# A change to a kernel

A Trainium2 kernel in raw Bass. Each change is traced through the code before it is run; then its result is given, and at the end why.

## The inputs

From the reference program:

~~~python
kernel_name = 'mk_gnn_ffn_d1_gnn_r8_f3a2f8'
~~~

The reference program's inputs, by name, type and shape:

~~~text
x: float32 [6250, 256]
src: int32 [106250]
dst: int32 [106250]
L0_gnn_W_rel: float32 [256, 512]
L0_gnn_b_rel: float32 [512]
L0_gnn_W_root: float32 [256, 512]
L0_gnn_W_ih: float32 [2048, 512]
L0_gnn_W_hh: float32 [2048, 512]
L0_gnn_b_ih: float32 [2048]
L0_gnn_b_hh: float32 [2048]
L0_gnn_W_fc: float32 [512, 256]
L0_gnn_b_fc: float32 [256]
L0_ffn_W_fx: float32 [256, 512]
L0_ffn_b_fx: float32 [512]
L0_ffn_W_x: float32 [256, 512]
L0_ffn_b_x: float32 [512]
L0_ffn_W_slice: float32 [64, 64]
L0_ffn_b_slice: float32 [64]
L0_ffn_W_q: float32 [64, 64]
L0_ffn_W_k: float32 [64, 64]
L0_ffn_W_v: float32 [64, 64]
L0_ffn_W_out: float32 [512, 256]
L0_ffn_b_out: float32 [256]
L0_ffn_temperature: float32 [1, 8, 1, 1]
~~~

## The kernel

This version passes the check below. Parts that the changes do not touch are left out, as marked.

~~~python
from contextlib import ExitStack
import concourse.bass as bass
from concourse import mybir
F32 = mybir.dt.float32
F32R = mybir.dt.float32r
F16 = mybir.dt.float16
I32 = mybir.dt.int32
ALU = mybir.AluOpType
ACT = mybir.ActivationFunctionType
AX = mybir.AxisListType
ds = bass.ds
P = 128
EPS = 1e-5
def build_program(nc, a, out):
    N, C = a["x"].shape
    (E,) = a["src"].shape
    HID = a["W_rel"].shape[1]
    G = a["W_slice"].shape[1]
    D = a["W_slice"].shape[0]
    H = a["temperature"].shape[1]
    HG = H * G
    WN = 125
    NW = N // WN
    NP = NW // 2
    CH = 18
# ... lines 26 to 28 left out
    CAP = CH * P
    ROUNDS = -(-E // CAP)
    GW = 5
    NG = NW // GW
    EP = max(E + CAP, ROUNDS * CAP)
    ER = E // WN
    NOWHERE = 8191
    KT = HID // P
    CT = C // P
    GATES = (0, 2, 3)
# ... lines 39 to 45 left out
    RP = N // P
    LR = 4
    NCH = RP // LR
    REST = N - RP * P
    assert NCH * LR == RP
    with ExitStack() as ctx:
        def sb(name, shape, dt=F32):
            return ctx.enter_context(nc.sbuf_tensor(name, shape, dt))
        def sem(name):
            return ctx.enter_context(nc.semaphore(name))
        def dram(name, shape, dt):
            return nc.dram_tensor(name, shape, dt).ap()
        table = dram("table", [N, 2 * C], F16)
        srcp = dram("srcp", [EP], I32)
        dstp = dram("dstp", [EP], I32)
# ... lines 61 to 65 left out
        w1_h = sb("w1_h", [P, 2 * CT, HID], F32R)
        w1_l = sb("w1_l", [P, 2 * CT, HID], F32R)
# ... lines 68 to 71 left out
        ring = sb("ring", [P, 2, CH, 2 * C], F16)
        oneh = sb("oneh", [P, 2, CH, P], F16)
# ... lines 74 to 83 left out
        xn16 = sb("xn16", [P, 2, 2 * C], F16)
# ... lines 85 to 88 left out
        x2t_h = sb("x2t_h", [P, CT, 2 * P], F32R)
        x2t_l = sb("x2t_l", [P, CT, 2 * P], F32R)
# ... lines 91 to 95 left out
        swt = sb("swt", [P, 2, KT, WN])
        biasx = sb("biasx", [P, HG])
        ident = sb("ident", [P, P])
        ident16 = sb("ident16", [P, P], F16)
        iota = sb("iota", [P, P], F16)
        wbase = sb("wbase", [P, NW + 2])
        rel = sb("rel", [P, 2, CH])
        sidx = sb("sidx", [P, 2, CH], I32)
        didx = sb("didx", [P, 2, CH], I32)
# ... lines 105 to 113 stand in the diff
        stats = sb("stats", [P, 2, LR, 6])
        mv = sb("mv", [P, 2, LR, 2])
        sd = sb("sd", [P, 2, LR])
        rstd = sb("rstd", [P, 2, LR])
        nmr = sb("nmr", [P, 2, LR])
        eps = sb("eps", [P, 1])
        mx8 = sb("mx8", [P, 2 * H])
        sm8 = sb("sm8", [P, 2 * H])
        rs8 = sb("rs8", [P, 2 * H])
        base_i = sb("base_i", [1, NW + 2], I32)
        flag_i = sb("flag_i", [1, 1], I32)
        col = sb("col", [P, 8])
        coli = sb("coli", [P, 1], I32)
        scratch = ring[:, :, :, :].rearrange("p a b c -> p (a b c)").bitcast(F32)
        words = LR * C
        lx = [scratch[:, k * words:(k + 1) * words].rearrange("p (r c) -> p r c", c=C) for k in range(3)]
        ln = [scratch[:, (3 + k) * words:(4 + k) * words].rearrange("p (r c) -> p r c", c=C) for k in range(2)]
# ... lines 131 to 148 stand in the diff
        def carve(parts, n):
            nonlocal at
            at += n
            assert at <= 9216
            return scratch[0:parts, at - n:at]
        wfx = carve(P, CT * HG).rearrange("p (k n) -> p k n", k=CT)
        tks = carve(P, CT * HG).rearrange("p (k n) -> p k n", k=CT)
        wout = carve(D, H * C).rearrange("p (h n) -> p h n", h=H)
        wqkv = carve(D, 3 * D).rearrange("p (k n) -> p k n", k=3)
        bfx, tokens, tokt, qt, kt, vv, att, attt, tmp = (carve(G, HG) for _ in range(9))
        ost = tokens
        flat_swt = swt[:, :, :, :].rearrange("p a b c -> p (a b c)")
        fsw = [raw[:, k * 1024:k * 1024 + 2 * KT * WN] for k in range(3)] + [flat_swt]
# ... lines 162 to 166 left out
        v_h, v_l = (w[:, FB * 1024:(FB + 1) * 1024].rearrange("p (j c) -> p j c", c=C) for w in (wih_hf, wih_lf))
        ps = ctx.enter_context(nc.psum_tensor("ps", [P, 8, 512], F32))
        SUM_A, SUM_B, XA, XX, HA, HB, TOK = 0, 1, 2, 3, 4, 5, 6
        gen_bank = (SUM_A, SUM_B, XA, XX, HA)
        f_bank = (TOK, TOK + 1, HA, HB)
        xx16 = ps[:, XX, :].bitcast(F16).rearrange("p (h q n) -> p h q n", h=2, q=2)
        ld_edges, ld_pads, ld_tab = sem("ld_edges"), sem("ld_pads"), sem("ld_tab")
# ... lines 174 to 180 stand in the diff
        ln_var, ln_sd, ln_rstd, ln_x, ln_hi = (
            sem(n) for n in ("ln_var", "ln_sd", "ln_rstd", "ln_x", "ln_hi"))
        ln_lo = [sem(f"ln_lo{k}") for k in range(2)]
        w1_free, wprep_t, wprep_h, wprep_l, wxt_t, wxt_c, wxs_m, wxs_c, w_ready = (
            sem(n) for n in ("w1_free", "wprep_t", "wprep_h", "wprep_l", "wxt_t", "wxt_c", "wxs_m", "wxs_c", "w_ready"))
        tok_zero = sem("tok_zero")
        gather_go = sem("gather_go")
        gen_idx, gen_rel, gen_hot, gen_mm, gen_zero, gen_high, gen_sum, gen_st = (
            sem(n) for n in ("gen_idx", "gen_rel", "gen_hot", "gen_mm", "gen_zero", "gen_high", "gen_sum", "gen_st"))
        gen_rows = [sem(f"gen_rows{k}") for k in range(3)]
# ... lines 191 to 198 left out
        xn_in, x_in = sem("xn_in"), sem("x_in")
# ... lines 200 to 230 left out
            return (3, NP - 1)
        def last_turns(turn):
            turn(NP - 1, True, True, True, False)
            turn(NP, False, True, True, False)
            turn(NP + 1, False, False, True, False)
        def three(eng, dst, wh, wl, xh, xl, first, last):
# ... lines 237 to 246 stand in the diff
                if k < NCH:
                    src = a["x"][0:RP * P, :].rearrange("(p r) c -> p r c", p=P)[:, k * LR:(k + 1) * LR, :]
# ... lines 249 to 299 stand in the diff
                for idx, t in ((sidx, srcp), (didx, dstp)):
                    sp.dma_start(idx[:, e, :], t[ds(base, CAP)].rearrange("(p j) -> p j", p=P)).then_inc(done, 16)
            with sp.If(general):
                sp.sem_inc(gen_st, 16)
                with sp.Fori(0, NG) as g:
                    with sp.Fori(0, ROUNDS) as r:
                        sp.wait_ge(gen_mm, (g * ROUNDS + r) * GW + 2)
                        load_edges(r * CAP, 0, gen_idx)
                    for i in range(GW):
                        sp.wait_ge(gen_sum, g * GW + i + 2)
                        sp.dma_start(sums[ds((g * GW + i) * WN, WN), :], agg[0:WN, 0, :]).then_inc(gen_st, 16)
                sp.wait_ge(gen_st, 16 * NW + 16)
            def edges(p, e):
# ... lines 313 to 318 left out
                base = sp.value_load(base_i[0:1, ds(w, 1)], min_val=0, max_val=E)
                load_edges(base, e, idx_in[e])
            def turn(t, gather, gnn, ffn, ahead):
                if gather:
                    if not (isinstance(t, int) and t == 0):
                        sp.wait_ge(xt_done, t)
                    for u, v in PARTS:
                        sp.dma_start(xn16[u:v, :, :], pair_rows(table, t, 2 * C)[u:v]).then_inc(xn_in, 16)
                    with sp.If(general):
# ... lines 328 to 338 left out
                    p = t - 1
                    if not (isinstance(p, int) and p == 0):
                        sp.wait_ge(res_st, 32 * p)
                    for u, v in PARTS:
                        sp.dma_start(xin[u:v, :, :], pair_rows(a["x"], p, C)[u:v]).then_inc(x_in, 16)
                if ahead:
# ... lines 345 to 351 stand in the diff
                for n in range(q * MT // 2, (q + 1) * MT // 2):
                    f, g = n // 3, GATES[n % 3]
                    r = g * HID + f * P
                    s = n % (MT // 2)
                    sp.dma_start(raw[:, s * HID:(s + 1) * HID], a["W_ih"][r:r + P, :]).then_inc(ld_wih, 16)
            sp.wait_ge(wprep_t, MT)
            sp.dma_start(raw[:, 0:KT * C].rearrange("p (k n) -> p k n", n=C),
                         a["W_fc"].rearrange("(k p) n -> p k n", p=P)).then_inc(ld_wfc, 16)
            lo, hi = turns(turn)
            with sp.Fori(lo, hi) as t:
# ... lines 362 to 367 left out
            sp.dma_start(wout, a["W_out"].rearrange("(h p) n -> p h n", p=D)).then_inc(ld_att, 16)
            for k, n in enumerate(("W_q", "W_k", "W_v")):
                sp.dma_start(wqkv[:, k, :], a[n]).then_inc(ld_att, 16)
            sp.dma_start(bfx, a["b_fx"].partition_broadcast(G)).then_inc(ld_att, 16)
# ... lines 372 to 387 left out
            with sp.Fori(1, FN) as n:
# ... lines 389 to 392 left out
                sp.wait_ge(f_st[k], 32 * (FN + (k == 0)))
        def after(eng, s, n):
            if not (isinstance(n, int) and n <= 0):
                eng.wait_ge(s, n)
        def valid(x):
            return x.rearrange("p k (e n) -> p (k e) n", n=P)[:, :, 0:WN]
# ... lines 399 to 410 stand in the diff
        def _(pool):
            pool.memset(ident[:, :], 0.0).then_inc(pool_step, 1)
            pool.iota(iota[:, :], [[1, P]], base=0, channel_multiplier=0,
                      allow_small_or_imprecise_dtypes=True).then_inc(consts, 1)
            pool.iota(wbase[:, :], [[WN, NW + 2]], base=0, channel_multiplier=0,
                      allow_small_or_imprecise_dtypes=True).then_inc(consts, 1)
            pool.iota(col[:, 7:8], [[0, 1]], base=0, channel_multiplier=WN,
# ... lines 418 to 420 left out
            pool.iota(sidx[:, 0, :], [[0, CH]], base=0, channel_multiplier=0).then_inc(pads_set, 1)
            pool.iota(didx[:, 0, :], [[0, CH]], base=NOWHERE, channel_multiplier=0).then_inc(pads_set, 1)
            pool.wait_ge(pool_step, 1)
            pool.affine_select(out=ident[:, :], in_=ident[:, :], compare_op=ALU.not_equal, fill=1.0,
                               base=0, pattern=[[-1, P]], channel_multiplier=1).then_inc(consts, 1)
            for x in (at_h, at_l, xt_h, xt_l):
# ... lines 427 to 441 stand in the diff
                pool.indirect_dma_start(ring[:, e, j, :], None, table,
                                        bass.IndirectOffsetOnAxis(ap=sidx[:, e, j:j + 1], axis=0)).then_inc(done, 16)
            with pool.If(general):
                with pool.Fori(0, NG) as g:
                    with pool.Fori(0, ROUNDS) as r:
                        n = g * ROUNDS + r
                        pool.wait_ge(gen_idx, n * 32 + 32)
                        pool.wait_ge(gen_mm, n * GW + 2)
                        pool.sem_inc(gather_go, 1)
                        for j in range(CH):
                            gather(0, j, gen_rows[j % 3])
                pool.wait_ge(gen_mm, NG * ROUNDS * GW + 2)
            def gathers(p):
                for e in range(2):
                    for k, used in enumerate((half_used[e], sum_done[e])):
# ... lines 457 to 459 left out
                        pool.sem_inc(gather_go, 1)
# ... lines 461 to 465 left out
            with pool.Fori(1, NP) as p:
# ... lines 467 to 472 left out
            with pool.Fori(0, FN) as n:
# ... lines 474 to 478 left out
        @block.scalar
        def _(act):
            act.wait_ge(consts, NCONST)
            def ln_dev(k):
                n, rows = (P, LR) if k < NCH else (REST, 1)
                act.wait_ge(ln_var, k + 1)
# ... lines 485 to 490 stand in the diff
                act.wait_ge(ln_rstd, k + 1)
                if k >= 2:
                    act.wait_ge(ln_hi, k - 1)
                    act.wait_ge(ln_lo[q], k // 2)
# ... lines 495 to 506 stand in the diff
            act.activation(wxs_h[:, :, :], sw[:, :, :], ACT.Copy).then_inc(wprep_h, 1)
            for n in range(MT):
                act.wait_ge(wprep_t, n + 1)
                act.activation(wih_h[:, :, n, :], ps[:, XA + n % 2, :].rearrange("p (k m) -> p k m", m=P),
                               ACT.Copy).then_inc(wprep_h, 1)
            act.wait_ge(ld_wfc, 16)
            act.activation(wfc_h[:, :, :], raw[:, 0:KT * C].rearrange("p (k n) -> p k n", n=C), ACT.Copy,
                           scale=0.5).then_inc(wprep_h, 1)
            def split_x(p):
                act.wait_ge(xt_done, p + 1)
                act.activation(valid(at_h[:, :, :]), bank_valid(XA), ACT.Copy).then_inc(xsplit_a, 1)
                for q, x in enumerate((xt_h, xt_l)):
                    for hh in range(CT):
                        act.activation(x[:, hh, :].rearrange("p (e n) -> p e n", n=P)[:, :, 0:WN],
                                       xx16[:, hh, q, :].rearrange("p (e n) -> p e n", n=P)[:, :, 0:WN],
                                       ACT.Copy).then_inc(xsplit_a, 1)
            def dev_x2(p):
                act.wait_ge(var_done, 2 * p + 2)
                act.activation(sd[0:WN, 0, 0:2], mv[0:WN, 0, 0:2, 1], ACT.Sqrt, bias=eps[0:WN, :]).then_inc(sd_done, 1)
            def norm_x2(p):
                act.wait_ge(rstd_done, 2 * p + 2)
                act.wait_ge(res_done, p + 1)
                for e in range(2):
                    act.activation(x2[0:WN, e, :], x2[0:WN, e, :], ACT.Identity,
                                   bias=nmr[0:WN, 0, e:e + 1], scale=rstd[0:WN, 0, e:e + 1]).then_inc(x2_norm, 1)
                act.wait_ge(x2_norm, 2 * p + 2)
                after(act, tok_mm, p)
                act.activation(x2_h[0:WN, :, :], x2[0:WN, :, :], ACT.Copy).then_inc(x2_hi, 1)
            def relu_h(p, q):
# ... lines 536 to 538 left out
                for m in (2 * q, 2 * q + 1):
                    act.activation(hf[:, m, :], ps[:, HA + q, (m % 2) * 256:(m % 2) * 256 + 256], ACT.Relu,
                                   bias=brel[:, m:m + 1]).then_inc(h_act, 1)
                act.wait_ge(h_act, KT * p + 2 * q + 2)
                act.activation(h_h[:, 2 * q:2 * q + 2, :], hf[:, 2 * q:2 * q + 2, :], ACT.Copy).then_inc(h_hi, 1)
            def split_x2t(p):
                act.wait_ge(x2t_mm, p + 1)
                act.activation(valid(x2t_h[:, :, :]), bank_valid(XX), ACT.Copy).then_inc(x2t_hi, 1)
            def gates(p, first, end):
                for n in range(first, end):
# ... lines 549 to 553 left out
                    act.activation(gate[:, g, f, :], ps[:, HA + s // 2, (s % 2) * 256:(s % 2) * 256 + 256], ACT.Tanh,
                                   bias=bgate[:, f, g:g + 1], scale=1.0 if g == 1 else 0.5).then_inc(gate_act, 1)
# ... lines 556 to 558 left out
            def copy_swt(p, e):
                act.wait_ge(swt_mm, 2 * p + e + 1)
                act.activation(swt[:, e, :, :], bank_valid(XA + e), ACT.Copy).then_inc(swt_done, 1)
            def high_hl(p, q):
# ... lines 563 to 565 left out
                act.activation(hl_h[:, 2 * q:2 * q + 2, :], hf[:, 2 * q:2 * q + 2, :], ACT.Copy).then_inc(hl_hi, 1)
            def turn(t, gather, gnn, ffn, ahead):
# ... lines 568 to 587 left out
                if ffn:
# ... lines 589 to 591 left out
                    act.activation(sw_h[0:WN, :, :], sw[0:WN, :, :], ACT.Copy).then_inc(sw_hi, 1)
# ... lines 593 to 602 left out
                if ffn:
# ... lines 604 to 606 left out
                    act.dma_start(swt_d[ds(p, 1)].rearrange("a p n -> p (a n)"),
                                  swt[:, :, :, :].rearrange("p e j n -> p (e j n)")).then_inc(swt_st, 16)
# ... lines 609 to 612 left out
            def f_high(n, k):
                act.wait_ge(f_in[k], 16 * n + 16)
                act.wait_ge(f_mm[k], n + 1)
                act.activation(fsw_h[k], fsw[k], ACT.Copy).then_inc(f_hi[k], 1)
# ... lines 617 to 622 left out
            for b in range(2):
                act.activation(v_h[:, 2 * b:2 * b + 2, :], ps[:, 3 + b, :].rearrange("p (j c) -> p j c", c=C),
                               ACT.Copy).then_inc(att_a, 1)
            with act.Fori(1, FN) as n:
# ... lines 627 to 629 left out
        @block.tensor
        def _(pe):
            pe.wait_ge(consts, NCONST)
            pe.wait_ge(w_ready, 4)
            zeros = at_h[:, :, :].rearrange("p k n -> p (k n)")
            for b in (TOK, TOK + 1):
                pe.matmul(ps[:, b, :], zeros[:, 0:P], zeros, start=True, stop=False).then_inc(tok_zero, 1)
# ... lines 637 to 643 stand in the diff
            last.then_inc(wxt_t, 1)
            pe.wait_ge(wxt_c, 2)
            wx4 = wxt.rearrange("p a b -> p (a b)").rearrange("p (c j n) -> p c j n", c=CT, j=KT)
            for h in (*range(0, H, 2), *range(1, H, 2)):
                u = (h % 2) * D
                if h == 1:
                    pe.wait_ge(pe_step, 1)
                for ct in range(CT):
                    pe.matmul(ps[:, HA + ct, h * G:(h + 1) * G], wx4[u:u + D, ct, h // 2, :], wsl[u:u + D, :],
                              start=True, stop=True)
                last = pe.matmul(ps[:, XA, h * G:(h + 1) * G], bxb[u:u + D, h // 2, :], wsl[u:u + D, :],
                                 start=True, stop=True)
# ... lines 656 to 686 stand in the diff
                if n < 2:
                    pe.wait_ge(wxs_c, 3)
                else:
                    pe.wait_ge(wprep_h, n)
                    pe.wait_ge(wprep_l, n)
                for k in range(KT):
                    last = pe.transpose(ps[:, XA + n % 2, k * P:(k + 1) * P], raw[:, s * HID + k * P:s * HID + (k + 1) * P],
                                        ident[:, :])
                last.then_inc(wprep_t, 1)
            def sums_of(p, e, k):
                if k == 0:
                    pe.wait_ge(hot_done[e], p + 1)
                for q in range(3):
                    pe.wait_ge(rows_in[e][k][q], LAND * p + LAND)
                    for i in LANDS[q]:
                        j = k * HALF + i
                        last = pe.matmul(ps[0:WN, SUM_A + e, :], oneh[:, e, j, 0:WN], ring[:, e, j, :],
                                         start=(j == 0), stop=(j == CH - 1))
# ... lines 705 to 720 left out
            def graph_layer(p):
# ... lines 722 to 724 left out
                for m in range(KT):
                    dst = ps[:, HA + m // 2, (m % 2) * 256:(m % 2) * 256 + 256]
# ... lines 727 to 739 left out
            def logits(p):
                pe.wait_ge(x2t_hi, p + 1)
                pe.wait_ge(x2t_lo, p + 1)
                for e in range(2):
                    for hh in range(CT):
                        dst = ps[0:WN, XA + e, :]
# ... lines 746 to 749 left out
            def cell_gates(p, n0, n1):
# ... lines 751 to 753 left out
                for n in range(n0, n1):
# ... lines 755 to 757 left out
                    dst = ps[:, HA + s // 2, (s % 2) * 256:(s % 2) * 256 + 256]
# ... lines 759 to 763 left out
            def token_sums(p):
# ... lines 765 to 773 left out
                for hh in range(CT):
                    for e in range(2):
                        c = slice(hh * P, (hh + 1) * P)
                        for i, (wx, s) in enumerate(((x2_h, sw_h), (x2_h, sw_l), (x2_l, sw_h))):
                            end = isinstance(p, int) and p == NP - 1 and e == 1 and i == 2
                            last = pe.matmul(ps[:, TOK + hh, :], wx[0:WN, e, c], s[0:WN, e, :], start=False, stop=end,
                                             skip_group_check=not end)
# ... lines 781 to 827 left out
            for k in range(FB):
                pe.sem_inc(f_mm[k], 1)
# ... lines 830 to 847 left out
            pe.matmul(ps[0:D, 4, :], wqkv[:, 1, :], tokt[:, :], start=True, stop=True).then_inc(att_pe, 1)
# ... lines 849 to 890 left out
        def _(dve):
            steps = [0]
            def link(ins):
                steps[0] += 1
                ins.then_inc(dve_step, 1)
                dve.wait_ge(dve_step, steps[0])
            dve.wait_ge(consts, NCONST)
            dve.tensor_copy(ident16[:, :], ident[:, :]).then_inc(w_ready, 1)
            def ln_stats(k):
                n, rows = (P, LR) if k < NCH else (REST, 1)
                q = k % 2
                dve.wait_ge(ln_in[k % 3], 16 * (k // 3 + 1))
                for r in range(rows):
                    steps[0] += 1
                    dve.bn_stats(stats[0:n, q, r, :], lx[k % 3][0:n, r, :]).then_inc(dve_step, 1)
                dve.wait_ge(dve_step, steps[0])
                for r in range(rows):
                    last = dve.bn_aggr(mv[0:n, q, r, :], stats[0:n, q, r, :])
                last.then_inc(ln_var, 1)
            def ln_scale(k):
                n, rows = (P, LR) if k < NCH else (REST, 1)
# ... lines 912 to 914 left out
                dve.scalar_tensor_tensor(out=nmr[0:n, q, 0:rows], in0=mv[0:n, q, 0:rows, 0], scalar=-1.0,
                                         in1=rstd[0:n, q, 0:rows], op0=ALU.mult, op1=ALU.mult).then_inc(ln_rstd, 1)
            def plan_a():
                dve.wait_ge(ld_tab, 32)
                link(dve.tensor_copy(edge_f[0:WN, 0:1], edge_i[0:WN, 0:1]))
                dve.tensor_scalar(pick[0:WN, 0:NW + 1], wbase[0:WN, 0:NW + 1], edge_f[0:WN, 0:1], None,
                                  ALU.is_gt).then_inc(plan_v, 1)
                link(dve.tensor_tensor(edge_le[0:WN, :], edge_i[0:WN, 0:ER], edge_i[0:WN, 1:ER + 1], ALU.is_le))
                dve.tensor_reduce(col[0:WN, 0:1], edge_le[0:WN, :], AX.X, ALU.add).then_inc(plan_v, 1)
            def plan_b():
                dve.wait_ge(plan_pe, 1)
                link(dve.tensor_scalar(col[0:NW + 1, 1:2], ps[0:NW + 1, 0, 0:1], 1.0, 0.0, ALU.subtract, ALU.max))
                dve.tensor_copy(coli[0:NW + 1, :], col[0:NW + 1, 1:2]).then_inc(plan_v, 1)
            def plan_c():
                dve.wait_ge(ld_rows, 16)
                link(dve.tensor_scalar(edge_le[0:NW + 1, :], edge_i[0:NW + 1, 0:ER], col[0:NW + 1, 7:8], None, ALU.is_lt))
                link(dve.tensor_reduce(col[0:NW + 1, 2:3], edge_le[0:NW + 1, :], AX.X, ALU.add))
                dve.scalar_tensor_tensor(out=col[0:NW + 1, 3:4], in0=col[0:NW + 1, 1:2], scalar=float(ER),
                                         in1=col[0:NW + 1, 2:3], op0=ALU.mult, op1=ALU.add).then_inc(plan_v, 1)
            def plan_d():
                dve.wait_ge(plan_pe, 2)
                link(dve.tensor_copy(row[:, 0, 0:NW + 1], ps[0:1, 1, 64:64 + NW + 1]))
                link(dve.tensor_tensor(row[:, 1, 0:NW], row[:, 0, 1:NW + 1], row[:, 0, 0:NW], ALU.subtract))
                link(dve.tensor_reduce(row[:, 2, 0:1], row[:, 1, 0:NW], AX.X, ALU.max))
                link(dve.tensor_scalar(row[:, 2, 1:2], row[:, 2, 0:1], float(CAP), None, ALU.is_gt))
                link(dve.tensor_scalar(row[:, 2, 2:3], ps[0:1, 1, 0:1], float(E), None, ALU.is_lt))
                link(dve.tensor_tensor(row[:, 2, 3:4], row[:, 2, 1:2], row[:, 2, 2:3], ALU.max))
                dve.tensor_copy(flag_i[:, :], row[:, 2, 3:4]).then_inc(plan_done, 1)
                link(dve.tensor_scalar(row[:, 3, 0:NW], row[:, 0, 0:NW], -1.0, float(E), ALU.mult, ALU.add))
# ... lines 944 to 950 stand in the diff
                    link(dve.tensor_tensor(bgate[:, :, g], braw[:, 0, g, :], braw[:, 1, g, :], ALU.add))
                for g in (0, 2):
                    link(dve.tensor_scalar(bgate[:, :, g], bgate[:, :, g], 0.5, None, ALU.mult))
                link(dve.tensor_copy(bxb, bxc.unsqueeze(2).to_broadcast([P, KT, P])))
                dve.wait_ge(wxt_t, 1)
                wx4 = wxt.rearrange("p a b -> p (a b)").rearrange("p (c n) -> p c n", c=CT)
                dve.tensor_copy(wx4, ps[:, XA:XA + 2, :]).then_inc(wxt_c, 2)
            def slice_weights():
                dve.wait_ge(wxs_m, 1)
                for ct in range(CT):
                    dve.tensor_tensor(sw[:, ct, :].rearrange("p (h g) -> p h g", g=G),
                                      ps[:, HA + ct, :].rearrange("p (h g) -> p h g", g=G),
                                      rtemp[:, :].unsqueeze(2).to_broadcast([P, H, G]), ALU.mult).then_inc(wxs_c, 1)
                b3 = biasx[:, :].rearrange("p (h g) -> p h g", g=G)
                link(dve.tensor_tensor(b3, ps[:, XA, :].rearrange("p (h g) -> p h g", g=G),
                                       bsl.unsqueeze(1).to_broadcast([P, H, G]), ALU.add))
                dve.tensor_tensor(b3, b3, rtemp[:, :].unsqueeze(2).to_broadcast([P, H, G]), ALU.mult).then_inc(wxs_c, 1)
                dve.wait_ge(wprep_h, 1)
# ... lines 969 to 996 stand in the diff
                dve.wait_ge(rel_sem, rel_n)
                for j in range(CH):
                    last = dve.tensor_scalar(oneh[:, e, j, 0:WN], iota[:, 0:WN], rel[:, e, j:j + 1], None, ALU.is_equal)
                last.then_inc(hot_sem, 1)
            with dve.If(general):
                dve.sem_inc(gen_sum, 1)
                with dve.Fori(0, NG) as g:
                    with dve.Fori(0, ROUNDS) as r:
                        n = g * ROUNDS + r
                        for i in range(GW):
                            if i == 0:
                                dve.wait_ge(gen_idx, n * 32 + 32)
                            if i != 1:
                                dve.wait_ge(gen_mm, n * GW + max(i + 1, 2))
                            one_hots(i % 2, 0, wbase[:, ds(g * GW + i, 1)], gen_rel, n * GW + i + 1, gen_hot)
                    dve.wait_ge(gen_zero, g + 1)
                    for i, b in enumerate(gen_bank):
                        dve.wait_ge(gen_st, (g * GW + i) * 16 + 16)
                        dve.tensor_copy(agg[0:WN, 1, :], ps[0:WN, b, 0:C]).then_inc(gen_high, 1)
                        dve.wait_ge(gen_high, g * GW + i + 1)
                        dve.tensor_tensor(agg[0:WN, 0, :], agg[0:WN, 1, :], ps[0:WN, b, C:2 * C],
                                          ALU.add).then_inc(gen_sum, 1)
# ... lines 1019 to 1037 left out
            def split_x(p):
                dve.wait_ge(xsplit_a, 5 * p + 1)
                dve.tensor_tensor(valid(at_l[:, :, :]), bank_valid(XA), valid(at_h[:, :, :]).bitcast(F32),
                                  ALU.subtract).then_inc(xsplit_v, 1)
# ... lines 1042 to 1064 left out
            def low_x2(p):
                dve.wait_ge(x2_hi, p + 1)
                after(dve, tok_mm, p)
                dve.tensor_tensor(x2_l[0:WN, :, :], x2[0:WN, :, :], x2_h[0:WN, :, :].bitcast(F32),
                                  ALU.subtract).then_inc(x2_lo, 1)
            def low_h(p, q):
                dve.wait_ge(h_hi, 2 * p + q + 1)
                dve.tensor_tensor(h_l[:, 2 * q:2 * q + 2, :], hf[:, 2 * q:2 * q + 2, :],
                                  h_h[:, 2 * q:2 * q + 2, :].bitcast(F32), ALU.subtract).then_inc(h_lo, 1)
            def low_x2t(p):
                dve.wait_ge(x2t_hi, p + 1)
                dve.tensor_tensor(valid(x2t_l[:, :, :]), bank_valid(XX), valid(x2t_h[:, :, :]).bitcast(F32),
                                  ALU.subtract).then_inc(x2t_lo, 1)
            def heads(x):
                return x[0:WN, :, :].rearrange("p e (h g) -> p (e h) g", g=G)
            def softmax(p):
# ... lines 1081 to 1088 left out
                dve.tensor_tensor(heads(sw), heads(sw), mx8[0:WN, :].unsqueeze(2).to_broadcast([WN, 2 * H, G]),
                                  ALU.subtract).then_inc(lg_sub, 1)
# ... lines 1091 to 1102 left out
            def low_sw(p):
                dve.wait_ge(sw_hi, p + 1)
                after(dve, tok_mm, p)
                dve.tensor_tensor(sw_l[0:WN, :, :], sw[0:WN, :, :], sw_h[0:WN, :, :].bitcast(F32),
                                  ALU.subtract).then_inc(sw_lo, 1)
# ... lines 1108 to 1115 left out
            def low_hl(p, q):
# ... lines 1117 to 1119 left out
                dve.tensor_tensor(hl_l[:, 2 * q:2 * q + 2, :], hf[:, 2 * q:2 * q + 2, :],
                                  hl_h[:, 2 * q:2 * q + 2, :].bitcast(F32), ALU.subtract).then_inc(hl_lo, 1)
            def turn(t, gather, gnn, ffn, ahead):
# ... lines 1123 to 1153 left out
                    cell_o(t - 1, 2)
                    cell_c(t - 1, 3)
                    cell_o(t - 1, 3)
                if gather:
                    add_halves(t, 1)
                if gnn:
# ... lines 1160 to 1165 stand in the diff
                dve.wait_ge(wprep_h, n + 2)
                dve.tensor_tensor(wih_l[:, :, n, :], ps[:, XA + n % 2, :].rearrange("p (k m) -> p k m", m=P),
                                  wih_h[:, :, n, :].bitcast(F32), ALU.subtract).then_inc(wprep_l, 1)
            dve.wait_ge(wprep_h, MT + 2)
            dve.scalar_tensor_tensor(out=wfc_l[:, :, :], in0=raw[:, 0:KT * C].rearrange("p (k n) -> p k n", n=C),
                                     scalar=0.5, in1=wfc_h[:, :, :].bitcast(F32), op0=ALU.mult,
                                     op1=ALU.subtract).then_inc(wprep_l, 1)
            lo, hi = turns(turn)
            with dve.Fori(lo, hi) as t:
                turn(t, True, True, True, True)
            last_turns(turn)
            def f_low(n, k):
                dve.wait_ge(f_hi[k], n + 1)
                dve.tensor_tensor(fsw_l[k], fsw[k], fsw_h[k].bitcast(F32), ALU.subtract).then_inc(f_lo[k], 1)
# ... lines 1180 to 1240 left out
            for k in range(FB):
                dve.sem_inc(f_out[k], 1)
# ... lines 1243 to 1268 left out
~~~

## The check

Each version is built for the chip and then run in the instruction-level simulator with its race detector on. The run must end, and the outputs must be finite and agree with the reference within bounds. A version can fail by a data race, a semaphore race, a deadlock, NaN or inf, wrong values, a read of memory that it has not written, or a refusal by the build. The simulator fills memory that was never written with NaN and refuses most reads of bytes that still belong to an earlier tile.

## Change 1, to the kernel above

~~~diff
--- before.py
+++ after.py
@@ -105,9 +105,11 @@
         ones = sb("ones", [P, 1])
         bfc = sb("bfc", [P, C])
         bout = sb("bout", [P, C])
-        brel = sb("brel", [P, KT])
+        bcols = sb("bcols", [P, 8 * KT])
         bgate = sb("bgate", [P, KT, 3])
-        braw = sb("braw", [P, 2, 3, KT])
+        braw = bcols[:, 0:6 * KT].rearrange("p (q j k) -> p q j k", q=2, j=3)
+        brel = bcols[:, 6 * KT:7 * KT]
+        bxc = bcols[:, 7 * KT:8 * KT]
         temp8 = sb("temp8", [P, H])
         rtemp = sb("rtemp", [P, H])
         extra = sb("extra", [P, 2, C])
@@ -131,18 +133,21 @@
         lt = [scratch[:, (5 + k) * words:(6 + k) * words].bitcast(F16).rearrange("p (r c) -> p r c", c=2 * C)
               for k in range(2)]
         edge_i = scratch[:, 7 * words:7 * words + ER + 1].bitcast(I32)
-        lt.append(scratch[:, 8600:8600 + C].bitcast(F16).rearrange("p (r c) -> p r c", c=2 * C))
+        rest16 = scratch[:, 8600:8600 + C].bitcast(F16).rearrange("p (r c) -> p r c", c=2 * C)
         row = scratch[0:1, 8100:8100 + 5 * (NW + 2)].rearrange("p (k n) -> p k n", k=5)
         pick = scratch[:, 8400:8400 + NW + 2]
         hot_words = oneh[:, :, :, :].rearrange("p a b c -> p (a b c)").bitcast(F32)
         edge_f = hot_words[:, 0:ER + 1]
         edge_le = hot_words[:, 1000:1000 + ER]
         raw = gate[:, :, :, :].rearrange("p a b c -> p (a b c)")
+        lt.append(raw[:, 4 * HID:4 * HID + words].bitcast(F16).rearrange("p (r c) -> p r c", c=2 * C))
+        def lt_of(k):
+            return lt[k % 3] if k < NCH else rest16
         wx_raw = sw[:, :, :]
         wxt = hf[:, :, :]
         wsl = swt[:, :, :, :].rearrange("p a b c -> p (a b c)")[:, 0:G]
         bsl = swt[:, :, :, :].rearrange("p a b c -> p (a b c)")[:, 64:64 + G]
-        bxc = swt[:, :, :, :].rearrange("p a b c -> p (a b c)")[:, 128:128 + KT]
+        brows = swt[:, :, :, :].rearrange("p a b c -> p (a b c)")[0:8 * KT, 768:768 + P]
         bxb = swt[:, :, :, :].rearrange("p a b c -> p (a b c)")[:, 256:256 + KT * P].rearrange(
             "p (k n) -> p k n", n=P)
         at = 0
@@ -174,7 +179,8 @@
         ld_small, ld_w1, ld_wih, ld_wx, ld_wfc = (sem(n) for n in ("ld_small", "ld_w1", "ld_wih", "ld_wx", "ld_wfc"))
         ld_rows = sem("ld_rows")
         ln_in = [sem(f"ln_in{k}") for k in range(3)]
-        ln_out = [sem(f"ln_out{k}") for k in range(2)]
+        ln_last = sem("ln_last")
+        ln_out = [sem(f"ln_out{k}") for k in range(3)]
         consts, dve_step, pe_step, pool_step = (
             sem(n) for n in ("consts", "dve_step", "pe_step", "pool_step"))
         pads_set, plan_v, plan_pe, plan_done = (sem(n) for n in ("pads_set", "plan_v", "plan_pe", "plan_done"))
@@ -237,10 +243,16 @@
             eng.matmul(dst, wh, xh, start=first, stop=False)
             eng.matmul(dst, wh, xl, start=False, stop=False)
             return eng.matmul(dst, wl, xh, start=False, stop=last)
+        def store_chunk(eng, k):
+            eng.wait_ge(ln_hi, k + 1)
+            eng.wait_ge(ln_lo[k % 2], k // 2 + 1)
+            if k < NCH:
+                dst = table[0:RP * P, :].rearrange("(p r) c -> p r c", p=P)[:, k * LR:(k + 1) * LR, :]
+                eng.dma_start(dst, lt_of(k)).then_inc(ln_out[k % 3] if k < NCH - 1 else ln_last, 16)
+            else:
+                eng.dma_start(table[RP * P:N, :], lt_of(k)[0:REST, 0, :]).then_inc(ln_last, 16)
         @block.sync
         def _(sp):
-            sp.dma_start(srcp[0:E].rearrange("(a b) -> a b", b=ER), a["src"].rearrange("(a b) -> a b", b=ER)).then_inc(ld_edges, 16)
-            sp.dma_start(dstp[0:E].rearrange("(a b) -> a b", b=ER), a["dst"].rearrange("(a b) -> a b", b=ER)).then_inc(ld_edges, 16)
             def load_chunk(k):
                 if k >= 3:
                     sp.wait_ge(ln_x, LR * (k - 2))
@@ -249,51 +261,16 @@
                     sp.dma_start(lx[k % 3], src).then_inc(ln_in[k % 3], 16)
                 else:
                     sp.dma_start(lx[k % 3][0:REST, 0, :], a["x"][RP * P:N, :]).then_inc(ln_in[k % 3], 16)
-            def store_chunk(k):
-                sp.wait_ge(ln_hi, k + 1)
-                sp.wait_ge(ln_lo[k % 2], k // 2 + 1)
-                if k < NCH:
-                    dst = table[0:RP * P, :].rearrange("(p r) c -> p r c", p=P)[:, k * LR:(k + 1) * LR, :]
-                    sp.dma_start(dst, lt[k % 2]).then_inc(ln_out[k % 2], 16)
-                else:
-                    sp.dma_start(table[RP * P:N, :], lt[2][0:REST, 0, :]).then_inc(ln_out[k % 2], 16)
             load_chunk(0)
+            sp.dma_start(dstp[0:E].rearrange("(a b) -> a b", b=ER), a["dst"].rearrange("(a b) -> a b", b=ER)).then_inc(ld_edges, 16)
             load_chunk(1)
             load_chunk(2)
-            with nc.allow_non_contiguous_dma(reason="bias vectors go down the partitions once"):
-                sp.dma_start(brel[:, :], a["b_rel"].rearrange("(k p) -> p k", p=P)).then_inc(ld_small, 16)
-                for j, g in enumerate(GATES):
-                    for q, b in enumerate(("b_ih", "b_hh")):
-                        v = a[b][g * HID:(g + 1) * HID].rearrange("(k p) -> p k", p=P)
-                        sp.dma_start(braw[:, q, j, :], v).then_inc(ld_small, 16)
-                sp.dma_start(bxc, a["b_x"].rearrange("(k p) -> p k", p=P)).then_inc(ld_small, 16)
-            sp.dma_start(bfc[:, :], a["b_fc"].partition_broadcast(P)).then_inc(ld_small, 16)
-            sp.dma_start(bout[:, :], a["b_out"].partition_broadcast(P)).then_inc(ld_small, 16)
-            sp.dma_start(bsl, a["b_slice"].partition_broadcast(P)).then_inc(ld_small, 16)
-            sp.dma_start(temp8[:, :], a["temperature"].rearrange("a h b c -> (a h b c)").partition_broadcast(P)).then_inc(ld_small, 16)
-            for k in range(2):
-                sp.dma_start(wsl[k * D:(k + 1) * D, :], a["W_slice"]).then_inc(ld_small, 16)
-            sp.dma_start(wx_raw, a["W_x"].rearrange("(k p) n -> p k n", p=P)).then_inc(ld_wx, 16)
-            sp.wait_ge(pads_set, 2)
-            for idx, t in ((sidx, srcp), (didx, dstp)):
-                sp.dma_start(t[E:EP].rearrange("(p b) -> p b", p=P), idx[:, 0, :]).then_inc(ld_pads, 16)
-            sp.wait_ge(ld_edges, 32)
-            sp.wait_ge(ld_pads, 32)
-            rows = dstp[0:E].rearrange("(p b) -> p b", b=ER)
-            nxt = dstp[ER:E + ER].rearrange("(p b) -> p b", b=ER)
-            sp.dma_start(edge_i[0:WN, 0:ER], rows).then_inc(ld_tab, 16)
-            with nc.allow_non_contiguous_dma(reason="one element a row"):
-                sp.dma_start(edge_i[0:WN, ER:ER + 1], nxt[:, 0:1]).then_inc(ld_tab, 16)
-            r4 = raw[:, 0:4 * HID].rearrange("p (k n) -> p k n", n=HID)
+            sp.dma_start(srcp[0:E].rearrange("(a b) -> a b", b=ER), a["src"].rearrange("(a b) -> a b", b=ER)).then_inc(ld_edges, 16)
             for k in range(NCH + 1):
                 if k + 3 <= NCH:
                     load_chunk(k + 3)
-                if k >= 1:
-                    store_chunk(k - 1)
-                if k == NCH - 2:
-                    sp.dma_start(r4[:, 0:CT, :], a["W_rel"].rearrange("(k p) n -> p k n", p=P)).then_inc(ld_w1, 16)
-                    sp.dma_start(r4[:, CT:2 * CT, :], a["W_root"].rearrange("(k p) n -> p k n", p=P)).then_inc(ld_w1, 16)
-            store_chunk(NCH)
+            for k in (NCH - 1, NCH):
+                store_chunk(sp, k)
             sp.wait_ge(plan_done, 2)
             general = sp.value_load(flag_i[0:1, 0:1], min_val=0, max_val=1)
             def load_edges(base, e, done):
@@ -345,7 +322,22 @@
                     edges(t + 1, 1)
             edges(0, 0)
             edges(0, 1)
+            r4 = raw[:, 0:4 * HID].rearrange("p (k n) -> p k n", n=HID)
+            sp.dma_start(r4[:, 0:CT, :], a["W_rel"].rearrange("(k p) n -> p k n", p=P)).then_inc(ld_w1, 16)
+            sp.dma_start(r4[:, CT:2 * CT, :], a["W_root"].rearrange("(k p) n -> p k n", p=P)).then_inc(ld_w1, 16)
+            for n, v in enumerate([a[b][g * HID:(g + 1) * HID] for b in ("b_ih", "b_hh") for g in GATES]
+                                  + [a["b_rel"], a["b_x"]]):
+                sp.dma_start(brows[KT * n:KT * n + KT, :], v.rearrange("(k p) -> k p", p=P)).then_inc(ld_small, 16)
+            sp.dma_start(bfc[:, :], a["b_fc"].partition_broadcast(P)).then_inc(ld_small, 16)
+            sp.dma_start(bout[:, :], a["b_out"].partition_broadcast(P)).then_inc(ld_small, 16)
+            sp.dma_start(bsl, a["b_slice"].partition_broadcast(P)).then_inc(ld_small, 16)
+            sp.dma_start(temp8[:, :], a["temperature"].rearrange("a h b c -> (a h b c)").partition_broadcast(P)).then_inc(ld_small, 16)
+            for k in range(2):
+                sp.dma_start(wsl[k * D:(k + 1) * D, :], a["W_slice"]).then_inc(ld_small, 16)
+            sp.dma_start(wx_raw, a["W_x"].rearrange("(k p) n -> p k n", p=P)).then_inc(ld_wx, 16)
             sp.wait_ge(w1_free, 2)
+            sp.wait_ge(ln_out[2], 16 * len(range(2, NCH - 1, 3)))
+            sp.wait_ge(ln_last, 32)
             for q in range(2):
                 if q:
                     sp.wait_ge(wprep_t, MT // 2)
@@ -399,12 +391,13 @@
         def bank_valid(b):
             return ps[:, b, :].rearrange("p (q n) -> p q n", n=P)[:, :, 0:WN]
         NCONST = 8
+        NSMALL = 8 + 3 + 1 + 2
         def ln_low(eng, k):
             n, rows = (P, LR) if k < NCH else (REST, 1)
             q = k % 2
             eng.wait_ge(ln_x, min(LR * (k + 1), LR * NCH + 1))
             eng.wait_ge(ln_hi, k + 1)
-            to = lt[q if k < NCH else 2]
+            to = lt_of(k)
             eng.tensor_tensor(to[0:n, 0:rows, C:2 * C], ln[q][0:n, 0:rows, :], to[0:n, 0:rows, 0:C],
                               ALU.subtract).then_inc(ln_lo[q], 1)
         @block.gpsimd
@@ -427,15 +420,31 @@
                 pool.memset(x[:, :, :].bitcast(F32), 0.0).then_inc(w_ready, 1)
             pool.memset(norm[:, :], 0.0).then_inc(consts, 1)
             pool.memset(pick[:, :], 0.0).then_inc(consts, 1)
-            ln_low(pool, 1)
-            ln_low(pool, 3)
+            pool.wait_ge(pads_set, 2)
+            for idx, t in ((sidx, srcp), (didx, dstp)):
+                pool.dma_start(t[E:EP].rearrange("(p b) -> p b", p=P), idx[:, 0, :]).then_inc(ld_pads, 16)
+            def low_chunk(k):
+                ln_low(pool, k)
+                store_chunk(pool, k)
+            low_chunk(0)
+            low_chunk(1)
+            pool.wait_ge(ld_edges, 32)
+            pool.wait_ge(ld_pads, 32)
+            rows = dstp[0:E].rearrange("(p b) -> p b", b=ER)
+            nxt = dstp[ER:E + ER].rearrange("(p b) -> p b", b=ER)
+            pool.dma_start(edge_i[0:WN, 0:ER], rows).then_inc(ld_tab, 16)
+            with nc.allow_non_contiguous_dma(reason="one element a row"):
+                pool.dma_start(edge_i[0:WN, ER:ER + 1], nxt[:, 0:1]).then_inc(ld_tab, 16)
+            for k in range(2, 6):
+                low_chunk(k)
             pool.wait_ge(plan_v, 3)
             pool.indirect_dma_start(edge_i[0:NW + 1, 0:ER], None, dstp[0:E].rearrange("(p b) -> p b", b=ER),
                                     bass.IndirectOffsetOnAxis(ap=coli[0:NW + 1, 0:1], axis=0)).then_inc(ld_rows, 16)
-            for k in range(5, NCH - 1, 2):
-                ln_low(pool, k)
-            pool.wait_ge(ln_out[0], 16 * ((NCH + 2) // 2))
-            pool.wait_ge(ln_out[1], 16 * ((NCH + 1) // 2))
+            for k in range(6, NCH - 1):
+                low_chunk(k)
+            for q in range(3):
+                pool.wait_ge(ln_out[q], 16 * len(range(q, NCH - 1, 3)))
+            pool.wait_ge(ln_last, 32)
             pool.wait_ge(plan_done, 2)
             general = pool.value_load(flag_i[0:1, 0:1], min_val=0, max_val=1)
             def gather(e, j, done):
@@ -485,6 +494,7 @@
                 act.activation(sd[0:n, k % 2, 0:rows], mv[0:n, k % 2, 0:rows, 1], ACT.Sqrt,
                                bias=eps[0:n, :]).then_inc(ln_sd, 1)
             ln_dev(0)
+            ln_dev(1)
             for k in range(NCH + 1):
                 n, rows = (P, LR) if k < NCH else (REST, 1)
                 q = k % 2
@@ -495,12 +505,12 @@
                 for r in range(rows):
                     act.activation(ln[q][0:n, r, :], lx[k % 3][0:n, r, :], ACT.Identity,
                                    bias=nmr[0:n, q, r:r + 1], scale=rstd[0:n, q, r:r + 1]).then_inc(ln_x, 1)
-                if k < NCH:
-                    ln_dev(k + 1)
+                if k + 2 <= NCH:
+                    ln_dev(k + 2)
                 act.wait_ge(ln_x, min(LR * (k + 1), LR * NCH + 1))
-                if 2 <= k < NCH:
-                    act.wait_ge(ln_out[q], 16 * (k // 2))
-                act.activation(lt[q if k < NCH else 2][0:n, 0:rows, 0:C], ln[q][0:n, 0:rows, :], ACT.Copy).then_inc(ln_hi, 1)
+                if 3 <= k < NCH:
+                    act.wait_ge(ln_out[k % 3], 16 * (k // 3))
+                act.activation(lt_of(k)[0:n, 0:rows, 0:C], ln[q][0:n, 0:rows, :], ACT.Copy).then_inc(ln_hi, 1)
             act.wait_ge(ld_w1, 32)
             act.activation(w1_h[:, :, :], raw[:, 0:4 * HID].rearrange("p (k n) -> p k n", n=HID), ACT.Copy).then_inc(w1_free, 1)
             act.wait_ge(wxs_c, 2)
@@ -637,7 +647,33 @@
             pe.wait_ge(plan_v, 2)
             pe.matmul(ps[0:NW + 1, 0, 0:1], pick[0:WN, 0:NW + 1], ones[0:WN, 0:1], start=True, stop=True)
             pe.matmul(ps[0:1, 1, 0:1], col[0:WN, 0:1], ones[0:WN, 0:1], start=True, stop=True).then_inc(plan_pe, 1)
+            pe.wait_ge(plan_v, 4)
+            pe.transpose(ps[0:1, 1, 64:64 + NW + 1], col[0:NW + 1, 3:4], ident[0:NW + 1, 0:NW + 1]).then_inc(plan_pe, 1)
+            pe.wait_ge(plan_done, 2)
+            general = pe.value_load(flag_i[0:1, 0:1], min_val=0, max_val=1)
+            with pe.If(general):
+                pe.sem_inc(gen_mm, 2)
+                with pe.Fori(0, NG) as g:
+                    pe.wait_ge(gen_sum, g * GW + 1)
+                    for b in gen_bank:
+                        pe.matmul(ps[:, b, :], zeros[:, 0:P], zeros, start=True, stop=False)
+                    with pe.Fori(0, ROUNDS) as r:
+                        n = g * ROUNDS + r
+                        for i, b in enumerate(gen_bank):
+                            pe.wait_ge(gen_hot, n * GW + i + 1)
+                            if i == 0:
+                                for k in range(3):
+                                    pe.wait_ge(gen_rows[k], n * (16 * CH // 3) + 16 * CH // 3)
+                            for j in range(CH):
+                                last = pe.matmul(ps[0:WN, b, :], oneh[:, i % 2, j, 0:WN], ring[:, 0, j, :],
+                                                 start=False, stop=False, skip_group_check=True)
+                            last.then_inc(gen_mm, 1)
+                    for b in gen_bank:
+                        last = pe.matmul(ps[:, b, :], zeros[:, 0:P], zeros, start=False, stop=True)
+                    last.then_inc(gen_zero, 1)
             pe.wait_ge(ld_wx, 16)
+            pe.wait_ge(ld_small, 16 * NSMALL)
+            pe.transpose(ps[:, 0, 64:64 + 8 * KT], brows, ident[0:8 * KT, 0:8 * KT])
             for ct in range(CT):
                 for j in range(KT):
                     last = pe.transpose(ps[:, XA + ct, j * P:(j + 1) * P], wx_raw[:, ct, j * P:(j + 1) * P], ident[:, :])
@@ -656,31 +692,6 @@
                 if h == H - 2:
                     last.then_inc(pe_step, 1)
             last.then_inc(wxs_m, 1)
-            pe.wait_ge(plan_v, 4)
-            pe.transpose(ps[0:1, 1, 64:64 + NW + 1], col[0:NW + 1, 3:4], ident[0:NW + 1, 0:NW + 1]).then_inc(plan_pe, 1)
-            pe.wait_ge(plan_done, 2)
-            general = pe.value_load(flag_i[0:1, 0:1], min_val=0, max_val=1)
-            with pe.If(general):
-                pe.sem_inc(gen_mm, 2)
-                pe.wait_ge(wxs_c, 3)
-                with pe.Fori(0, NG) as g:
-                    pe.wait_ge(gen_sum, g * GW + 1)
-                    for b in gen_bank:
-                        pe.matmul(ps[:, b, :], zeros[:, 0:P], zeros, start=True, stop=False)
-                    with pe.Fori(0, ROUNDS) as r:
-                        n = g * ROUNDS + r
-                        for i, b in enumerate(gen_bank):
-                            pe.wait_ge(gen_hot, n * GW + i + 1)
-                            if i == 0:
-                                for k in range(3):
-                                    pe.wait_ge(gen_rows[k], n * (16 * CH // 3) + 16 * CH // 3)
-                            for j in range(CH):
-                                last = pe.matmul(ps[0:WN, b, :], oneh[:, i % 2, j, 0:WN], ring[:, 0, j, :],
-                                                 start=False, stop=False, skip_group_check=True)
-                            last.then_inc(gen_mm, 1)
-                    for b in gen_bank:
-                        last = pe.matmul(ps[:, b, :], zeros[:, 0:P], zeros, start=False, stop=True)
-                    last.then_inc(gen_zero, 1)
             for n in range(MT):
                 s = n % (MT // 2)
                 pe.wait_ge(ld_wih, 16 * (MT // 2) * (1 + n // (MT // 2)))
@@ -944,7 +955,9 @@
                 link(dve.tensor_scalar(row[:, 4, 0:NW], row[:, 3, 0:NW], row[:, 2, 3:4], None, ALU.mult))
                 dve.tensor_tensor(base_i[:, 0:NW], row[:, 0, 0:NW], row[:, 4, 0:NW], ALU.add).then_inc(plan_done, 1)
             def bias_rows():
-                dve.wait_ge(ld_small, 16 * (1 + 6 + 1 + 3 + 1 + 2))
+                dve.wait_ge(ld_small, 16 * NSMALL)
+                dve.wait_ge(wxt_t, 1)
+                link(dve.tensor_copy(bcols[:, :], ps[:, 0, 64:64 + 8 * KT]))
                 link(dve.tensor_scalar(rtemp[:, :], temp8[:, :], 0.1, 5.0, ALU.max, ALU.min))
                 link(dve.reciprocal(rtemp[:, :], rtemp[:, :]))
                 for g in range(3):
@@ -969,28 +982,21 @@
                 dve.wait_ge(wxs_c, 2)
                 dve.tensor_tensor(wxs_l[:, :, :], sw[:, :, :], wxs_h[:, :, :].bitcast(F32), ALU.subtract).then_inc(wprep_l, 1)
             ln_stats(0)
+            ln_stats(1)
             for k in range(NCH + 1):
                 ln_scale(k)
-                if k < NCH:
-                    ln_stats(k + 1)
-                if k % 2:
-                    ln_low(dve, k - 1)
-                if k == 1:
+                if k + 2 <= NCH:
+                    ln_stats(k + 2)
+                if k == 4:
                     plan_a()
-                if k == 3:
+                if k == 6:
                     plan_b()
-                if k == 6:
-                    bias_rows()
-                if k == 8:
+                if k == 9:
                     plan_c()
-                if k == 10:
+                if k == 11:
                     plan_d()
             ln_low(dve, NCH - 1)
             ln_low(dve, NCH)
-            dve.wait_ge(w1_free, 1)
-            dve.tensor_tensor(w1_l[:, :, :], raw[:, 0:4 * HID].rearrange("p (k n) -> p k n", n=HID),
-                              w1_h[:, :, :].bitcast(F32), ALU.subtract).then_inc(w1_free, 1)
-            slice_weights()
             general = dve.value_load(flag_i[0:1, 0:1], min_val=0, max_val=1)
             def one_hots(e, idx, base, rel_sem, rel_n, hot_sem):
                 dve.tensor_scalar(rel[:, e, :], didx[:, idx, :], base, None, ALU.subtract).then_inc(rel_sem, 1)
@@ -1160,6 +1166,11 @@
                     low_hl(t - 1, 0)
                     low_hl(t - 1, 1)
             hots(0, 0)
+            dve.wait_ge(w1_free, 1)
+            dve.tensor_tensor(w1_l[:, :, :], raw[:, 0:4 * HID].rearrange("p (k n) -> p k n", n=HID),
+                              w1_h[:, :, :].bitcast(F32), ALU.subtract).then_inc(w1_free, 1)
+            bias_rows()
+            slice_weights()
             for n in range(MT):
                 if n == MT // 2:
                     hots(0, 1)
~~~

### Trace

1. The diff in order.
 - `bcols` replaces `brel` and `braw`; `braw`, `brel`, `bxc` become views of it.
 - Third table slot `lt[2]` goes to `raw[:, 4*HID:...]`; `rest16` keeps 8600; `brows` is in `swt`.
 - `ln_out` has three semaphores, and `ln_last` is new.
 - `store_chunk(eng, k)` is shared; SP stores only chunks NCH-1 and NCH.
 - SP puts edge copies among the x loads and moves weight and bias loads after `edges(0, 1)`; it adds waits before W_ih.
 - Pool issues the pads and `edge_i` loads, and does low halves and stores for chunks 0 to NCH-2.
 - ACT and DVE run deviations and statistics two chunks ahead.
 - PE runs plan and general path before weight preparation, and transposes `brows` into bank 0.
 - DVE delays `bias_rows`, `w1_l` and `slice_weights` until after `hots(0, 0)`.

2. `bcols` layout. With KT=4, `brows` takes 32 partitions, columns 768:896 of `swt`, which has 2*4*125=1000 columns. Neighbours are 0:64, 64:128 and 256:768, all disjoint. Rows are ih gates 0-11, hh gates 12-23, b_rel 24-27, b_x 28-31. After the transpose, `braw` is columns 0:24 in (q, j, k) order, `brel` 24:28, `bxc` 28:32. These match.

3. Small-load count: 8 bias rows, `bfc`, `bout`, `bsl`, `temp8`, two `wsl`: 14. `NSMALL` is 8+3+1+2=14. The identity slice is [32,32], the output [128,32]. DVE waits `wxt_t` 1, carried by a later PE transpose, and the TensorE skill page says PE completes in program order. The copy is linked before `bgate` and `bxb` read it. ACT receives `brel` behind `wxs_c` 2.

4. Space of `lt[2]`. `gate` as `raw` holds six HID=512 pieces, 3072 words; the slot is 2048:3072, with `words`=4*256=1024. W_rel and W_root fill 0:2048. W_ih overlaps the slot, but SP first waits `ln_out[2]` and `ln_last` 32. The final chunk in that slot either counts on `ln_out[2]` or is NCH-1 on `ln_last`. No overwrite remains.

5. Slot counts need a sample NCH. NCH=12 fits the constants; it is used as a worked value. Pool stores 0..10: `ln_out[0]` gets 0,3,6,9 = 64, `ln_out[1]` gets 1,4,7,10 = 64, `ln_out[2]` gets 2,5,8 = 48. ACT at k=3 waits `ln_out[0]` 16, at k=7 `ln_out[1]` 32, at k=11 `ln_out[2]` 48. Each is exactly the previous user of that slot. Two stores on one `ln_out` cannot overlap because the next copy waits the earlier one. `ln_last` is tested only at its full 32.

6. Can `ln_lo` be met by the wrong engine? Pool increments for 0..10, DVE for 11 and 12. DVE's chunk 11 needs `ln_hi` 12, whose ACT normalization waited `ln_lo[1]` 5, namely 1,3,5,7,9. Chunk 12 is behind `ln_lo[0]` 6, namely 0,2,...,10. The increments are ordered.

7. Two-ahead statistics. ACT does `ln_dev(0)`, `ln_dev(1)`, then x(k) and `ln_dev(k+2)`. DVE scale(k) precedes stats(k+2) on parity q, and has waited for Sqrt(k). Does scale(k+2) overwrite `rstd[q]` while x(k) reads it? Its Sqrt(k+2) was queued behind x(k), and ScalarE is strict FIFO, so its signal comes later. Sqrt(k+2) overwrites `sd[q]` only after x(k) waited `ln_rstd` k+1. The `lx` reload waits for ACT's LR*(k-2) increments, themselves behind the statistics. These reuses close.

8. Deadlock through the plan. Pool does 0 and 1, loads `edge_i`, does 2..5, then waits `plan_v` 3. DVE reaches k=6: stats(8) needs load 8, which needs x(5), which needs `ln_lo[1]` 2 from 1 and 3. All exist. After `plan_b` Pool issues the row gather and goes to chunk 6. At k=9 stats(11) needs x(8), needing `ln_lo[0]` 4, including chunk 6, now reachable. `plan_c` gets `ld_rows`, and `plan_d` gets PE's second result, because PE no longer has weight work in front. SP's stores of 11 and 12 follow DVE's two low halves. No cycle.

9. Pads and edges. Pool waits `pads_set` 2, then `ld_edges` 32 and `ld_pads` 32 before reading `dstp`. SP's later reads of padded arrays follow `plan_done`, reached through `ld_tab`. `sidx` is overwritten only after that.

10. General path removed `pe.wait_ge(wxs_c, 3)`. The weight matmuls now follow the general matmuls. Could bank 0 or XA be rewritten while DVE reads a last sum? PE waits `ld_small` and `ld_wx`; SP issues these only after its general block waits `gen_st` 16*NW+16, behind `gen_sum`. The banks are free. On the ordinary path `plan_b` has consumed bank 0 before `plan_v` 3.

11. Late DVE work. After `hots(0, 0)` DVE waits `w1_free` 1; SP has issued W_rel before its own `w1_free` wait and ACT copies it. ACT then waits `wxs_c` 2 from `slice_weights`, whose PE inputs need no later ACT work. The `flag_i` write is followed by linked DVE instructions before `value_load`.

12. Table reads. Pool waits all three `ln_out` totals and `ln_last` before gathers. SP also reads `table` directly in `pair_rows(table, 0)`. SP's visible waits cover chunks 2,5,8,11,12; ACT's copies, seen through `ln_hi` 12, cover 0,1,3,4,6,7. Chunks 9 and 10 are not covered by a printed SP wait and now come from Pool's queue. The DMA skill page gives no order between issues without the semaphore. Before the change, chunks 10 to 12 had no printed SP completion wait either, on SP's queue. An indirect order through Pool, such as `gather_go` or the loop-start lines, would lie in omitted lines. This remains an open risk, not a demonstrated failure.

13. Weighing. Counts, aliases and the plan chain close. The riskiest new access is SP's first table read against Pool's stores of chunks 9 and 10; printed lines give only Pool's `ln_out` waits, with the link to SP out of sight. The riskiest one that closes fully is W_ih over `lt[2]`, closed by `sp.wait_ge(ln_out[2], ...)` and `sp.wait_ge(ln_last, 32)`. The forecast is a pass, with a data race as the alternative.

Verdict before the run: it passes the check (chance of passing: 62 in 100).

### Result

The version failed with a data race.

~~~text
RaceCondition: Single-core race (core 0)
READ(table) without proper synchronization with prior op WRITE(table) that updates ln_out0 to 64, but this READ only waited on ln_out0 >= 48. Both are SDMA packets (numbered per (queue, engine) ring, over the whole run, in the order their producers registered them): prior is packets on SWDGE queue 0 (qPoolDynamic) engines 0,1,2,3,4,5,6,7,8,9,10,11,12,13,14,15 (#14 on engine 0); current is packets on HWDGE queue of SP (qSPDynamicHW) engines 0,1,2,3,4,5,6,7,8,9,10,11,12,13,14,15 (#51 on engine 0): different DMA queues, and nothing but a waited semaphore orders packets across queues. Remedy: wait [cut]
Prior Instruction I-772 :  PL DMACopy wait:S[ln_lo1]>=5 out=[dt.float16@table_set+18432:[[24576, 128], [1, 2048]]] in=[dt.float16@ring_set+10240:[[18432, 128], [1, 2048]]] queue=qPoolDynamic mode=Copy oob_is_err=True cce_op=AluOpType.bypass single_packet=False ant_dge_precooked=False  update:S[ln_out0]+=16
Current Instruction I-243 :  SP DMACopy out=[dt.float16@xn16_set:[[1024, 112], [512, 2], [1, 512]]] in=[dt.float16@table_set:[[512, 112], [64000, 2], [1, 512]]] queue=qSPDynamicHW mode=Copy oob_is_err=True cce_op=AluOpType.bypass single_packet=False ant_dge_precooked=True  update:S[xn_in]+=16
~~~

## Trying a fix

Step 12 found this fault: the prior write, at `table_set+18432`, is Pool's store of chunk 9, raising `ln_out0` to 64; SP's `xn16` read holds only 48. Chunk 10 on `ln_out[1]` is equally uncovered. SP needs both full totals, beside its `ln_out[2]` wait, before any table read.

~~~diff
--- before.py
+++ after.py
@@ -337,5 +337,6 @@
             sp.dma_start(wx_raw, a["W_x"].rearrange("(k p) n -> p k n", p=P)).then_inc(ld_wx, 16)
             sp.wait_ge(w1_free, 2)
-            sp.wait_ge(ln_out[2], 16 * len(range(2, NCH - 1, 3)))
+            for q in range(3):
+                sp.wait_ge(ln_out[q], 16 * len(range(q, NCH - 1, 3)))
             sp.wait_ge(ln_last, 32)
             for q in range(2):
~~~

The three totals and the kept `ln_last` wait of 32 cover every table store before SP's first `xn16` read. Each total is the final count, so no later increment can disturb it. Pool issues those stores without needing anything SP does after this point, so no deadlock should arise. The remaining risk is a second race behind the first, in the late bias loads or in the omitted lines. Chance of passing: 86 in 100.

The patched version passed the check.

The run confirms that full waits on all three `ln_out` totals close the race, and the check shows no second fault. The patched version was not run on a chip. The patch cures the fault and keeps Pool's stores; it gives up only the overlap of SP's W_ih loads with the stores not yet landed. The two added totals could also stand later, after `sp.wait_ge(wprep_t, MT)`, since SP's table reads begin only in its turns.

## Why change 1 failed

The deciding rule is the Trainium skill's, on its DMA page: a DMA that reads what an earlier one wrote needs its issuing engine to have waited for the full completion count. Being on the same queue does not replace that wait.

Before the change SP issued both the stores and the reads, and no printed SP wait reached the `ln_out` counts of chunks 10 to 12. The shared queue alone ordered nothing, but a chain through later DMAs did. SP issued the W_ih loads after those stores on the same queue, PE waited for `ld_wih`, and SP waited for `wprep_t` at MT before its turns. The same page says that a completion increment lands only after every earlier write from its DMA engine, and these 128-partition loads use all 16 engines. Pool's stores of chunks 9 and 10 are on other rings, so on the ordinary path nothing places them ahead of the W_ih loads, and that chain no longer covers them.

The trace in hindsight. Step 12 reached the pair: "Chunks 9 and 10 are not covered by a printed SP wait and now come from Pool's queue." It left room for an order in omitted lines and called the gap an open risk; step 13 still forecast a pass. The printed lines weighed more than that: `turn` skips its `xt_done` wait when t is 0, SP's added waits name only `ln_out[2]` and `ln_last`, and on the ordinary path no printed line hands Pool's knowledge of the other totals to SP.

Step 12 also set the old kernel's missing `ln_out` wait beside the new one as if the two were alike. It missed the chain through the W_ih loads, which covered the old stores and does not cover Pool's.

Step 5 took NCH=12 as a sample. The message confirms it: 24576 / 2048 = 12. Its counts decide the case and hold, and the patched version waits for exactly its totals of 64, 64 and 48.

To carry over. When DMA stores move to another engine's queue, list each reader of that DRAM buffer and the highest completion value its own engine knows, directly or through a chain. A final wait held by a different engine does not count unless a chain carries it to the reader. A chain may also run through the full completion of a later DMA behind the stores on the same rings, and moving the stores to another queue breaks such a chain.
